# A change to a kernel

A Trainium2 kernel in raw Bass. Each change is traced through the code before it is run; then its result is given, and at the end why.

## The inputs

From the reference program:

~~~python
kernel_name = 'mk_adaln_d1_jaxref_r4_08cac4'
~~~

The reference program's inputs, by name, type and shape:

~~~text
L0_attn_X: float32 [2, 2048, 512]
L0_attn_S_n: float32 [2, 512]
L0_attn_W_Q: float32 [512, 512]
L0_attn_hh_b: float32 [512]
L0_attn_gn_weight: float32 [512]
L0_attn_gn_bias: float32 [512]
L0_ffn_lut: float32 [16]
L0_ffn_gate_idx: int32 [1376, 512]
L0_ffn_up_idx: int32 [1376, 512]
L0_ffn_down_idx: int32 [512, 1376]
L0_c: float32 [2, 512]
L0_wmod: float32 [512, 3072]
~~~

## The kernel

This version passes the check below. Parts that the changes do not touch are left out, as marked.

~~~python
from contextlib import ExitStack, contextmanager
import numpy as np
import concourse.bass as bass
from concourse import mybir
F32 = mybir.dt.float32
F16 = mybir.dt.float16
I32 = mybir.dt.int32
ALU = mybir.AluOpType
ACT = mybir.ActivationFunctionType
AX = mybir.AxisListType.X
RMAX = bass.bass_isa.ReduceOp.max
P = 128
BATCH, T, C = 2, 2048, 512
BLK = 512
A = BLK // P
K = C // P
NB = T // BLK
F = 1376
J = -(-F // P)
F_LAST = F - (J - 1) * P
GRP, GSZ = 32, 16
ROPE = 64
S = 2
G = BATCH * NB // S
LUT = 16
EPS = 1e-5
# ... lines 27 to 32 stand in the diff
        self.eng, self.sem, self.base, self.n = eng, sem, 0, 0
    def step(self, ins):
        ins.then_inc(self.sem, 1)
        self.n += 1
        self.eng.wait_ge(self.sem, self.base + self.n)
    @contextmanager
    def loop(self, first, end, per):
        start = self.base + self.n
        with self.eng.Fori(first, end) as i:
            self.base, self.n = start + (i - first) * per, 0
            yield i
            assert self.n == per, self.n
        self.base, self.n = start + (end - first) * per, 0
def reach(eng, sem, value):
    if not isinstance(value, int) or value > 0:
        eng.wait_ge(sem, value)
def build(nc, x, wq, hh_b, gn_w, gn_b, lut, idx, c_t, wmod, cos, sin, out):
    x2_dram = nc.dram_tensor("x2_dram", (BATCH, NB, P, A * C), F32, kind="Internal").ap()
    x_rows = x.rearrange("b (m p q) n -> b m p q n", p=P, q=A)
    x_toks = x.rearrange("b (m a p) n -> b m p a n", p=P, a=A)
    x2_rows = x2_dram.rearrange("b m p (q n) -> b m p q n", q=A)
    out_rows = out.rearrange("b (m p q) n -> b m p q n", p=P, q=A)
    with ExitStack() as ctx:
        def sb(name, shape, dt):
            return ctx.enter_context(nc.sbuf_tensor(name, shape, dt))
        def sem(name):
# ... lines 59 to 65 stand in the diff
        H = work[:, 0:A * C].rearrange("p (a n) -> p a n", a=A)
        hq_all = work[:, A * C:2 * A * C].bitcast(F16)
        hq = [hq_all[:, h * K * BLK:(h + 1) * K * BLK].rearrange("p (k n) -> p k n", k=K) for h in range(2)]
        R = [sb(f"R{i}", [P, A * C], F32) for i in range(2)]
        xa = sb("xa", [P, A, C], F32)
        h32 = sb("h32", [P, 2, BLK], F32)
        sq = sb("sq", [P, 2, BLK], F32)
        WQ = [sb(f"WQ{h}", [P, K, C], F16) for h in range(2)]
# ... lines 74 to 79 left out
        ident = sb("ident", [P, P], F32)
# ... lines 81 to 86 left out
        st = sb("st", [P, A, 6], F32)
        mv = sb("mv", [P, A, 2], F32)
        ls = sb("ls", [P, 5, A], F32)
        gs = sb("gs", [P, 4, A * GRP], F32)
        col = sb("col", [P, 16], F32)
        hd = sb("hd", [P, S, BLK], F32)
# ... lines 93 to 112 stand in the diff
        ln_stats = sem("ln_stats"); xn_ready = sem("xn_ready"); xt_ready = sem("xt_ready")
        h32_ready = sem("h32_ready"); hi_ready = sem("hi_ready"); lo_ready = sem("lo_ready")
# ... lines 115 to 121 stand in the diff
        block = ctx.enter_context(nc.Block())
        LN_A = [0, 1, 2, 3, 8, 9, 10, 11]
        LN_B = [4, 5, 6, 7, 12, 13, 14, 15]
        R_A = [0, 1, 2, 3, 6, 7, 8, 9]
# ... lines 126 to 135 stand in the diff
            def x2_of_block(b, q):
                return x2_dram.rearrange("b m p (q n) -> b q p m n", q=A)[b, q]
            sp.dma_start(cT[:], c_t).then_inc(const_in, 16)
            sp.dma_start(lutS[:], lut.partition_broadcast(P)).then_inc(const_in, 16)
            sp.dma_start(hhS[:], hh_b.partition_broadcast(P)).then_inc(const_in, 16)
            sp.dma_start(gnw[:], gn_w).then_inc(const_in, 16)
            sp.dma_start(gnb[:], gn_b).then_inc(const_in, 16)
            load_x(x_toks[0, 0], 0)
            wq_f32 = hid[0][:, 0:2 * K * C].bitcast(F32).rearrange("p (k n) -> p k n", k=K)
# ... lines 145 to 218 stand in the diff
            pool.wait_ge(id_zero, 1)
            nc.gpsimd.affine_select(out=ident[:], in_=ident[:], compare_op=ALU.not_equal, fill=1.0, base=0,
# ... lines 221 to 232 stand in the diff
                for k in range(K):
                    act.wait_ge(xt_ready, K * m + k + 1)
                    reach(act, lo_ready, K * m + max(k - 1, 0))
# ... lines 236 to 241 left out
                    nc.scalar.activation(dest[:, k], h32[:, k % 2], ACT.Copy).then_inc(hi_ready, 1)
            def tanh(n, a):
                act.wait_ge(pre_tanh, A * n + a + 1)
                nc.scalar.activation(H[:, a], H[:, a], ACT.Tanh, scale=c_isq).then_inc(tanh_ready, 1)
            def square(n, a):
                act.wait_ge(centered, A * n + a + 1)
                reach(act, sq_summed, A * n + max(a - 1, 0))
                nc.scalar.activation(sq[:, a % 2], H[:, a], ACT.Square).then_inc(squared, 1)
            def silu(g, j, s):
                u = (g * J + j) * S + s
                act.wait_ge(gu_ready, u + 1)
                reach(act, hd_ready, u - 1 if g or s else u)
                nc.scalar.activation(sg[:, s], bank(GU[2 * s]), ACT.Silu, scale=c_is).then_inc(silu_ready, 1)
            def hid_hi(g, j, s):
                u = (g * J + j) * S + s
# ... lines 257 to 316 stand in the diff
            steps = Steps(dve, dstep)
            step = steps.step
# ... lines 319 to 321 left out
            def rsqrt(x_, t_, y_):
                step(v.tensor_scalar(t_.bitcast(I32), x_.bitcast(I32), 1, None, ALU.logical_shift_right))
                step(v.tensor_scalar(y_.bitcast(I32), t_.bitcast(I32), -1.0, RSQRT_SEED, ALU.mult, ALU.add))
                for _ in range(3):
# ... lines 326 to 335 stand in the diff
                    ins = v.bn_aggr(mv[:, a], st[:, a])
                step(ins)
                reach(dve, xn_ready, m)
                step(v.tensor_scalar(ls[:, 0], mv[:, :, 1], EPS, None, ALU.add))
# ... lines 340 to 349 stand in the diff
                Q = bank(QY[a % 2])
                half = ROPE // 2
                at = (q * A + a) * half
# ... lines 353 to 378 left out
            def group_scale(n, b):
                dve.wait_ge(sq_summed, A * n + A)
                step(v.tensor_scalar(gs[:, 1], gs[:, 1], 1.0 / GSZ, EPS, ALU.mult, ALU.add))
                rsqrt(gs[:, 1], gs[:, 2], gs[:, 3])
                r = gs[:, 3].rearrange("p (a g) -> p a g", a=A)
                ga = vec[:, GA, :, b].unsqueeze(2).broadcast_to((P, A, GRP))
                step(v.tensor_tensor(r, r, ga, ALU.mult))
# ... lines 386 to 397 stand in the diff
                    v.scalar_tensor_tensor(Rk, bank(TB[k % 2]), gnw[:, k:k + 1], Rk, ALU.mult, ALU.add) \
                     .then_inc(x2_ready, 1)
            def group_norm(n, q):
# ... lines 401 to 427 stand in the diff
                dve.wait_ge(silu_ready, u + 1)
                v.scalar_tensor_tensor(hd[:, s], bank(GU[2 * s + 1]), c_kappa, sg[:, s], ALU.mult, ALU.mult) \
                 .then_inc(hd_ready, 1)
            def hid_lo(g, j, s):
                u = (g * J + j) * S + s
                dve.wait_ge(hid_hi_ready, u + 1)
                at = bass.ds((j * S + s) * BLK, BLK)
                v.tensor_tensor(hid[1][:, at], hd[:, s], hid[0][:, at], ALU.subtract).then_inc(hid_ready, 1)
# ... lines 436 to 492 left out
                .then_inc(vec_ready, 1)
            for b in range(BATCH):
# ... lines 495 to 574 stand in the diff
                        reach(pe, h32_ready, K * m)
                        reach(pe, x2_ready, K * a_blocks)
                    else:
# ... lines 578 to 584 stand in the diff
                reach(pe, o_ready, y_before)
                for a in range(A):
                    reach(pe, q_taken, A * n + max(a - 1, 0))
                    for k in range(K):
                        for i, (wp, hp) in enumerate(SPLIT):
                            ins = nc.tensor.matmul(bank(QY[a % 2]), hq[hp][:, k, a * P:(a + 1) * P], WQ[wp][:, k],
                                                   start=(k == 0 and i == 0), stop=(k == K - 1 and i == 2))
                    ins.then_inc(q_ready, 1)
            def transpose_g(n, m):
                pe.wait_ge(g_ready, n + 1)
                pe.wait_ge(h32_ready, K * (m + 1))
                for k in range(K):
                    if k >= 2:
                        pe.wait_ge(x2_ready, K * n + k - 1)
                    for a in range(A):
                        ins = nc.tensor.transpose(bank(TB[k % 2])[:, a * P:(a + 1) * P],
                                                  H[:, a, k * P:(k + 1) * P], ident[:])
                    ins.then_inc(gt_ready, 1)
            def gate_up(g, j, s):
                u = (g * J + j) * S + s
                reach(pe, hd_ready, u - 1 if g or s else u)
                for t in range(2):
                    for k in range(K):
                        for i, (wp, hp) in enumerate(SPLIT):
                            at = (2 * j + t) * BLK + k * P
                            ins = nc.tensor.matmul(bank(GU[2 * s + t]), W[wp][:, bass.ds(at, P)], h2[hp][:, s, k],
                                                   start=(k == 0 and i == 0), stop=(k == K - 1 and i == 2))
                ins.then_inc(gu_ready, 1)
            def down(g, s, q, par):
# ... lines 614 to 621 left out
                ins.then_inc(y_ready, 1)
            def mod_vec(sections, slot):
                for s in sections:
                    pe.wait_ge(mod_in[s], 16)
# ... lines 626 to 632 stand in the diff
                pe.wait_ge(mod_in[s], 16)
# ... lines 634 to 698 stand in the diff
    angle = np.arange(T, dtype=np.float32)[:, None] * inv_freq[None, :]
    lay = lambda a: np.ascontiguousarray(
# ... lines 701 to 718 left out
~~~

## The check

Each version is built for the chip and then run in the instruction-level simulator with its race detector on. The run must end, and the outputs must be finite and agree with the reference within bounds. A version can fail by a data race, a semaphore race, a deadlock, NaN or inf, wrong values, a read of memory that it has not written, or a refusal by the build. The simulator fills memory that was never written with NaN and refuses most reads of bytes that still belong to an earlier tile.

## Change 1, to the kernel above

~~~diff
--- before.py
+++ after.py
@@ -27,6 +27,8 @@
 RSQRT_SEED = float(0x5F3759DF)
 EXP1 = float(1 << 23)
 SA, CA, GA, SB, CB, GB = range(6)
+NCH = 3 * J
+AHEAD = 4
 SPLIT = ((0, 0), (0, 1), (1, 0))
 class Steps:
     def __init__(self, eng, sem):
@@ -59,7 +61,9 @@
             return ctx.enter_context(nc.semaphore(name))
         w_all = sb("w_all", [P, 2 * 3 * J * BLK], F16)
         W = [w_all[:, h * 3 * J * BLK:(h + 1) * 3 * J * BLK] for h in range(2)]
-        mod_w = w_all[:, 0:2 * 6 * K * C].bitcast(F32).rearrange("p (s k n) -> p s k n", s=6, k=K)
+        MOD_AT = (0, 8, 16, 24, NCH + 16, NCH + 24)
+        mod_w = [w_all[:, at * BLK:at * BLK + 2 * K * C].bitcast(F32).rearrange("p (k n) -> p k n", k=K)
+                 for at in MOD_AT]
         hid = [sb(f"hid{h}", [P, J * S * BLK], F16) for h in range(2)]
         h2 = [sb(f"h2_{h}", [P, S, K, BLK], F16) for h in range(2)]
         work = sb("work", [P, 2 * A * C], F32)
@@ -93,20 +97,30 @@
         ps = ctx.enter_context(nc.psum_tensor("ps", [P, 8 * BLK], F32))
         def bank(i):
             return ps[:, i * BLK:(i + 1) * BLK]
-        GU, TB, QY, MASK = (0, 1, 2, 3), (4, 5), (6, 7), (4, 5, 6)
-        idxb = [h32[:, i, :].bitcast(I32) for i in range(2)]
-        bit = [sq[:, i, :].bitcast(I32) for i in range(2)]
-        pairs = [work[:, :].rearrange("p (g n) -> p g n", n=BLK)[:, g, :] for g in range(8)], \
-                [R[g // 4][:, g % 4 * BLK:(g % 4 + 1) * BLK] for g in range(8)]
+        GU, TB, QY = (0, 1, 2, 3), (4, 5), (6, 7)
+        h2_flat = [h.rearrange("p s k n -> p (s k n)").bitcast(F32) for h in h2]
+        def part(t, i):
+            return t[:, i * BLK:(i + 1) * BLK]
+        class Scratch:
+            def __init__(self, idx, bit, mask, pairs):
+                self.idx, self.bit = [i.bitcast(I32) for i in idx], [b.bitcast(I32) for b in bit]
+                self.mask, self.pairs = [m.bitcast(I32) for m in mask], pairs
+        in_attn = Scratch([part(h2_flat[0], i) for i in (0, 1)], [part(h2_flat[0], i) for i in (2, 3)],
+                          [part(h2_flat[1], i) for i in (0, 1, 2)],
+                          [[part(hid[i][:, :].bitcast(F32), g) for g in range(8)] for i in range(2)])
+        in_ffn = Scratch([h32[:, i] for i in range(2)], [sq[:, i] for i in range(2)], [xa[:, i] for i in range(3)],
+                         [[part(work, g) for g in range(8)], [part(R[g // 4], g % 4) for g in range(8)]])
+        def scratch(early):
+            return in_attn if early else in_ffn
         (c_wqmax, c_wqall, c_sq, c_isq, c_s, c_is, c_sh, c_kappa, c_kappa2, c_e, c_tmp) = \
             (col[:, i:i + 1] for i in range(11))
-        x_in = sem("x_in"); rows_in = [sem("rows_in0"), sem("rows_in1")]
+        x_in = sem("x_in"); x_in_h = sem("x_in_h"); rows_in = [sem("rows_in0"), sem("rows_in1")]
         wq_in = sem("wq_in"); const_in = sem("const_in"); rope_in = sem("rope_in")
         mod_in = [sem(f"mod_in{s}") for s in range(6)]
         idx_in = [sem("idx_in0"), sem("idx_in1")]
         x2_out = sem("x2_out"); y_out = sem("y_out")
         id_zero = sem("id_zero"); id_ready = sem("id_ready"); wq_all = sem("wq_all")
-        dstep = sem("dstep"); astep = sem("astep")
+        dstep = sem("dstep")
         silu_c = sem("silu_c"); vec_mm = sem("vec_mm"); row_mm = sem("row_mm")
         vec_ready = sem("vec_ready"); row_ready = sem("row_ready")
         wq_max = sem("wq_max"); wq_ready = sem("wq_ready"); scales_ready = sem("scales_ready")
@@ -115,7 +129,7 @@
         q_ready = sem("q_ready"); q_taken = sem("q_taken"); pre_tanh = sem("pre_tanh"); tanh_ready = sem("tanh_ready")
         centered = sem("centered"); squared = sem("squared"); sq_summed = sem("sq_summed")
         g_ready = sem("g_ready"); gt_ready = sem("gt_ready"); x2_ready = sem("x2_ready")
-        bit_ready = sem("bit_ready"); pairs_ready = sem("pairs_ready"); w_built = sem("w_built")
+        idx_used = sem("idx_used"); bit_ready = sem("bit_ready"); w_hi = sem("w_hi"); pairs_ready = sem("pairs_ready"); w_built = sem("w_built")
         gu_ready = sem("gu_ready"); silu_ready = sem("silu_ready"); hd_ready = sem("hd_ready")
         hid_hi_ready = sem("hid_hi_ready"); hid_ready = sem("hid_ready")
         y_ready = sem("y_ready"); o_ready = sem("o_ready")
@@ -126,10 +140,14 @@
         R_D = [4, 5, 10, 11, 12, 13, 14, 15]
         @block.sync
         def _(sp):
-            def load_x(src, m):
-                reach(sp, xt_ready, 4 * m)
-                sp.dma_start(xa[:], src).then_inc(x_in, 16)
-            def load_rows(r, src, count):
+            def load_x(src, m, tile=xa):
+                reach(sp, xt_ready, K * m if tile is xa else 0)
+                sp.dma_start(tile[:], src).then_inc(x_in if tile is xa else x_in_h, 16)
+            def load_idx(w, par, early):
+                reach(sp, idx_used, w - 1)
+                sp.dma_start(scratch(early).idx[par], idx[w] if isinstance(w, int) else
+                             idx[bass.ds(w, 1)].squeeze(0)).then_inc(idx_in[par], 16)
+            def load_rows(r, src):
                 sp.dma_start(R[r].rearrange("p (q n) -> p q n", q=A), src).then_inc(rows_in[r], 16)
             def rows_of_block(b, q):
                 return x.rearrange("b (m p q) n -> b q p m n", p=P, q=A)[b, q]
@@ -145,74 +163,85 @@
             sp.dma_start(wq_f32, wq.rearrange("(k p) n -> p k n", p=P)).then_inc(wq_in, 16)
             mod_v = wmod.rearrange("(k p) (s n) -> s p k n", p=P, s=6)
             for s in (SA, CA, GA):
-                sp.dma_start(mod_w[:, s], mod_v[s]).then_inc(mod_in[s], 16)
+                sp.dma_start(mod_w[s], mod_v[s]).then_inc(mod_in[s], 16)
             sp.dma_start(cosT[:], cos).then_inc(rope_in, 16)
             sp.dma_start(sinT[:], sin).then_inc(rope_in, 16)
-            load_rows(0, rows_of_block(0, 0), 0)
+            load_rows(0, rows_of_block(0, 0))
             for s in (SB, CB, GB):
-                sp.dma_start(mod_w[:, s], mod_v[s]).then_inc(mod_in[s], 16)
+                sp.dma_start(mod_w[s], mod_v[s]).then_inc(mod_in[s], 16)
+            load_idx(0, 0, True)
+            load_idx(1, 1, True)
             for q in range(NB):
-                n = q
                 if q + 1 < NB:
-                    load_x(x_toks[0, q + 1], LN_A[n] + 1)
-                    reach(sp, x2_out, 16 * n)
-                    load_rows((n + 1) % 2, rows_of_block(0, q + 1), 0)
-                sp.wait_ge(x2_ready, K * (n + 1))
-                if n:
-                    sp.wait_ge(x2_out, 16 * n)
-                sp.dma_start(x2_of_block(0, q), R[n % 2].rearrange("p (q n) -> p q n", q=A)).then_inc(x2_out, 16)
+                    load_x(x_toks[0, q + 1], q + 1)
+                    reach(sp, x2_out, 16 * q)
+                    load_rows((q + 1) % 2, rows_of_block(0, q + 1))
+                for i in range(2, AHEAD + 2):
+                    if i == AHEAD + 1:
+                        sp.wait_ge(x2_ready, K * (q + 1))
+                        sp.dma_start(x2_of_block(0, q), R[q % 2].rearrange("p (q n) -> p q n", q=A)) \
+                          .then_inc(x2_out, 16)
+                    w = AHEAD * q + i
+                    if w < AHEAD * NB:
+                        load_idx(w, w % 2, True)
             sp.wait_ge(x2_out, 16 * NB)
-            for s in range(S + 1):
-                load_x(x2_rows[0, s], LN_B[s])
-            for w in range(2):
-                if w == 0:
-                    sp.wait_ge(lo_ready, K * (LN_B[S - 1] + 1))
-                sp.dma_start(idxb[w], idx[w]).then_inc(idx_in[w], 16)
-            with sp.Fori(1, (3 * J + 1) // 2) as i:
-                for w in range(2):
-                    sp.wait_ge(w_built, 2 * i + w - 1)
-                    sp.dma_start(idxb[w], idx[bass.ds(2 * i + w, 1)].squeeze(0)).then_inc(idx_in[w], 16)
+            load_x(x2_rows[0, 0], LN_B[0])
+            load_x(x2_rows[0, 1], LN_B[1], H)
+            sp.wait_ge(lo_ready, K * (LN_B[1] + 1))
+            for w in (AHEAD * NB, AHEAD * NB + 1):
+                load_idx(w, w % 2, False)
+            with sp.Fori(AHEAD * NB // 2 + 1, NCH // 2) as i:
+                for par in range(2):
+                    load_idx(2 * i + par, par, False)
+            load_idx(NCH - 1, 0, False)
             def load_ffn_block(blk):
                 load_x(x2_rows[blk // NB, blk % NB], LN_B[blk])
+            def out_rows_of(g, s, first):
+                blk = g * S + s
+                with sp.Fori(first, first + A // 2) as q:
+                    sp.wait_ge(o_ready, blk * A + q + 1)
+                    sp.dma_start(out_rows[blk // NB, blk % NB, :, bass.ds(q, 1), :].squeeze(1),
+                                 R[R_D[blk] % 2][:, bass.ds(q * C, C)]).then_inc(y_out, 16)
             def down_io(g):
-                b = g * S // NB
-                if g + 1 < G:
-                    load_ffn_block((g + 1) * S + 1)
                 for s in range(S):
-                    r = R_D[g * S + s]
-                    m = (g * S + s) % NB
-                    with sp.Fori(0, A) as q:
-                        d = (g * S + s) * A + q
-                        sp.wait_ge(o_ready, d + 1)
-                        sp.dma_start(out_rows[b, m, :, bass.ds(q, 1), :].squeeze(1),
-                                     R[r % 2][:, bass.ds(q * C, C)]).then_inc(y_out, 16)
-                    sp.wait_ge(y_out, 16 * (g * S + s + 1) * A)
+                    out_rows_of(g, s, 0)
+                    if g + 1 < G and s == 0:
+                        load_ffn_block((g + 1) * S + 1)
+                    if g == 0 and s == 1:
+                        load_x(x_toks[1, 0], LN_A[NB])
+                    if g == 1 and s == 1:
+                        load_ffn_block(3 * S)
+                    out_rows_of(g, s, A // 2)
             def load_down_rows(g, s):
-                b = g * S // NB
-                load_rows(R_D[g * S + s] % 2, x2_rows[b, (g * S + s) % NB], 0)
+                blk = g * S + s
+                if g >= 2:
+                    sp.wait_ge(y_out, 16 * A * (blk - 1))
+                load_rows(R_D[blk] % 2, x2_rows[blk // NB, blk % NB])
             for g in range(G):
+                if g == 0:
+                    sp.wait_ge(w_built, NCH)
+                    load_ffn_block(S)
                 if g == 1:
                     for q in range(NB):
                         n = NB + q
                         if q == 0:
-                            load_x(x_toks[1, 0], LN_A[n])
-                            load_rows(R_A[n] % 2, rows_of_block(1, 0), 0)
+                            sp.wait_ge(y_out, 16 * A * (S - 1))
+                            load_rows(R_A[n] % 2, rows_of_block(1, 0))
                         if q + 1 < NB:
                             load_x(x_toks[1, q + 1], LN_A[n] + 1)
+                            if q == 0:
+                                sp.wait_ge(y_out, 16 * A * S)
                             reach(sp, x2_out, 16 * n)
-                            load_rows(R_A[n + 1] % 2, rows_of_block(1, q + 1), 0)
+                            load_rows(R_A[n + 1] % 2, rows_of_block(1, q + 1))
                         sp.wait_ge(x2_ready, K * (n + 1))
-                        sp.wait_ge(x2_out, 16 * n)
-                        sp.dma_start(x2_of_block(1, q), R[R_A[n] % 2].rearrange("p (q n) -> p q n", q=A)).then_inc(x2_out, 16)
+                        sp.dma_start(x2_of_block(1, q), R[R_A[n] % 2].rearrange("p (q n) -> p q n", q=A)) \
+                          .then_inc(x2_out, 16)
                     sp.wait_ge(x2_out, 16 * BATCH * NB)
                     load_ffn_block(2 * S)
-                if g == 2:
-                    load_ffn_block(3 * S)
-                if g == 0:
-                    sp.wait_ge(w_built, 3 * J)
                 for s in range(S):
                     load_down_rows(g, s)
                 down_io(g)
+            sp.wait_ge(y_out, 16 * A * BATCH * NB)
         @block.gpsimd
         def _(pool):
             nc.gpsimd.memset(ident[:], 0.0).then_inc(id_zero, 1)
@@ -221,12 +250,42 @@
                                     pattern=[[-1, P]], channel_multiplier=1).then_inc(id_ready, 1)
             pool.wait_ge(wq_max, 1)
             nc.gpsimd.partition_all_reduce(c_wqall, c_wqmax, P, RMAX).then_inc(wq_all, 1)
+            def split_lo(m, hi, lo):
+                for k in range(K):
+                    pool.wait_ge(hi_ready, K * m + k + 1)
+                    nc.gpsimd.tensor_tensor(lo[:, k], h32[:, k % 2], hi[:, k], ALU.subtract).then_inc(lo_ready, 1)
+            def table_lo(w, par, early):
+                pool.wait_ge(w_hi, w + 1)
+                hi, lo = (W[h][:, bass.ds(w * BLK, BLK)] for h in range(2))
+                nc.gpsimd.tensor_tensor(lo, scratch(early).pairs[par][0], hi, ALU.subtract).then_inc(w_built, 1)
+            split_lo(0, hq[0], hq[1])
+            with pool.Fori(0, NB - 1) as q:
+                table_lo(AHEAD * q, 0, True)
+                split_lo(q + 1, hq[0], hq[1])
+                for i in range(1, AHEAD):
+                    table_lo(AHEAD * q + i, i % 2, True)
+            for w in range(AHEAD * (NB - 1), AHEAD * NB):
+                table_lo(w, w % 2, True)
+            for s in range(S):
+                split_lo(LN_B[s], h2[0][:, s], h2[1][:, s])
+            with pool.Fori(AHEAD * NB // 2, NCH // 2) as i:
+                for par in range(2):
+                    table_lo(2 * i + par, par, False)
+            table_lo(NCH - 1, 0, False)
+            for g in range(G):
+                if g == 1:
+                    split_lo(LN_A[NB], hq[0], hq[1])
+                    with pool.Fori(LN_A[NB] + 1, LN_A[2 * NB - 1] + 1) as m:
+                        split_lo(m, hq[0], hq[1])
+                if g + 1 < G:
+                    for s in range(S):
+                        split_lo(LN_B[(g + 1) * S + s], h2[0][:, s], h2[1][:, s])
         @block.scalar
         def _(act):
-            def norm(m):
+            def norm(m, x_=xa):
                 act.wait_ge(ln_stats, m + 1)
                 for a in range(A):
-                    ins = nc.scalar.activation(xa[:, a], xa[:, a], ACT.Identity,
+                    ins = nc.scalar.activation(x_[:, a], x_[:, a], ACT.Identity,
                                                bias=ls[:, 3, a:a + 1], scale=ls[:, 2, a:a + 1])
                 ins.then_inc(xn_ready, 1)
             def affine(m, scale, shift, b, dest, dest_free):
@@ -257,60 +316,84 @@
                 act.wait_ge(hd_ready, u + 1)
                 nc.scalar.activation(hid[0][:, bass.ds((j * S + s) * BLK, BLK)], hd[:, s], ACT.Copy) \
                   .then_inc(hid_hi_ready, 1)
-            def pair_tables(w, par):
+            def pair_tables(w, par, early):
                 act.wait_ge(bit_ready, w + 1)
                 reach(act, w_built, w - 1)
+                s_ = scratch(early)
                 for g in range(8):
-                    ins = nc.scalar.activation(pairs[par][g], bit[par], ACT.Identity,
+                    ins = nc.scalar.activation(s_.pairs[par][g], s_.bit[par], ACT.Identity,
                                                bias=lutS[:, 2 * g:2 * g + 1], scale=lutD[:, g:g + 1])
                 ins.then_inc(pairs_ready, 1)
+            def tanh_squares(n):
+                tanh(n, 0); tanh(n, 1); square(n, 0); tanh(n, 2)
+                square(n, 1); tanh(n, 3); square(n, 2); square(n, 3)
             act.wait_ge(const_in, 80)
             nc.scalar.activation(cT[:], cT[:], ACT.Silu).then_inc(silu_c, 1)
             act.wait_ge(vec_ready, 1)
-            with act.Fori(0, NB) as q:
-                norm(q)
-                affine(q, CA, SA, 0, hq[0], lambda: act.wait_ge(q_ready, A * q))
-                tanh(q, 0); tanh(q, 1); square(q, 0); tanh(q, 2)
-                square(q, 1); tanh(q, 3); square(q, 2); square(q, 3)
+            norm(0)
+            affine(0, CA, SA, 0, hq[0], lambda: None)
+            pair_tables(0, 0, True)
+            with act.Fori(0, NB - 1) as q:
+                norm(q + 1)
+                pair_tables(AHEAD * q + 1, 1, True)
+                tanh_squares(q)
+                affine(q + 1, CA, SA, 0, hq[0], lambda: act.wait_ge(q_ready, A * q + A))
+                for i in range(2, AHEAD + 1):
+                    pair_tables(AHEAD * q + i, i % 2, True)
+            w = AHEAD * (NB - 1)
+            pair_tables(w + 1, 1, True)
+            tanh_squares(NB - 1)
+            for i in range(2, AHEAD):
+                pair_tables(w + i, i % 2, True)
             act.wait_ge(vec_ready, 2)
+            act.wait_ge(w_built, AHEAD * NB)
             for s in range(S):
-                norm(LN_B[s])
+                norm(LN_B[s], H if s else xa)
                 affine(LN_B[s], CB, SB, 0, h2[0][:, s], lambda: None)
-            norm(LN_B[S])
-            for w in range(3):
-                pair_tables(w, w % 2)
-            with act.Fori(0, (J - 1) // 2) as it:
-                for jj in range(2):
-                    for t in range(3):
-                        w = 3 + 3 * jj + t
-                        pair_tables(6 * it + w, w % 2)
-                    j = 2 * it + jj
-                    silu(0, j, 0); silu(0, j, 1); hid_hi(0, j, 0); hid_hi(0, j, 1)
-            silu(0, J - 1, 0); silu(0, J - 1, 1); hid_hi(0, J - 1, 0); hid_hi(0, J - 1, 1)
+            first = AHEAD * NB
+            pair_tables(first, 0, False)
+            with act.Fori(0, (NCH - 1 - first) // 2) as j:
+                for s in range(S):
+                    silu(0, j, s)
+                    pair_tables(first + 2 * j + s + 1, (s + 1) % 2, False)
+                    hid_hi(0, j, s)
+            with act.Fori((NCH - 1 - first) // 2, J) as j:
+                for s in range(S):
+                    silu(0, j, s)
+                    hid_hi(0, j, s)
+            def gate_units(g, first, end):
+                with act.Fori(first, end) as j:
+                    for s in range(S):
+                        silu(g, j, s)
+                        hid_hi(g, j, s)
             for g in range(G):
                 if g == 1:
-                    with act.Fori(0, NB) as q:
+                    norm(LN_A[NB])
+                    gate_units(g, 0, 1)
+                    affine(LN_A[NB], CA, SA, 1, hq[0], lambda: None)
+                    gate_units(g, 1, 2)
+                    def attn_unit(q, i):
+                        j = 2 + 2 * q + i // S
+                        silu(g, j, i % S)
+                        hid_hi(g, j, i % S)
+                    with act.Fori(0, NB - 1) as q:
                         n, m = NB + q, LN_A[NB] + q
-                        norm(m)
-                        silu(g, 2 * q, 0); hid_hi(g, 2 * q, 0)
-                        affine(m, CA, SA, 1, hq[0], lambda: act.wait_ge(q_ready, A * n))
-                        silu(g, 2 * q, 1); hid_hi(g, 2 * q, 1)
-                        tanh(n, 0); tanh(n, 1); square(n, 0); tanh(n, 2)
-                        square(n, 1); tanh(n, 3); square(n, 2); square(n, 3)
-                        silu(g, 2 * q + 1, 0); hid_hi(g, 2 * q + 1, 0)
-                        silu(g, 2 * q + 1, 1); hid_hi(g, 2 * q + 1, 1)
-                if g > 0:
-                    if g + 1 < G:
-                        norm(LN_B[(g + 1) * S])
-                    with act.Fori(2 * NB if g == 1 else 0, J) as j:
-                        for s in range(S):
-                            silu(g, j, s)
-                            hid_hi(g, j, s)
+                        norm(m + 1)
+                        tanh_squares(n)
+                        attn_unit(q, 0)
+                        affine(m + 1, CA, SA, 1, hq[0], lambda: act.wait_ge(q_ready, A * n + A))
+                        for i in range(1, 2 * S):
+                            attn_unit(q, i)
+                    tanh_squares(2 * NB - 1)
+                    for i in range(2 * S):
+                        attn_unit(NB - 1, i)
+                    gate_units(g, 2 + 2 * NB, J)
+                if g > 1:
+                    gate_units(g, 0, J)
                 if g + 1 < G:
                     for s in range(S):
                         blk = (g + 1) * S + s
-                        if s:
-                            norm(LN_B[blk])
+                        norm(LN_B[blk])
                         affine(LN_B[blk], CB, SB, blk // NB, h2[0][:, s], lambda: None)
         @block.vector
         def _(dve):
@@ -326,10 +409,14 @@
                     step(v.tensor_tensor(t_, y_, y_, ALU.mult))
                     step(v.scalar_tensor_tensor(t_, t_, -0.5, x_, ALU.mult, ALU.mult))
                     step(v.scalar_tensor_tensor(y_, t_, 1.5, y_, ALU.add, ALU.mult))
-            def stats(m):
-                dve.wait_ge(x_in, 16 * m + 16)
+            def stats(m, x_=xa):
+                if x_ is xa:
+                    late = not isinstance(m, int) or m > LN_B[1]
+                    dve.wait_ge(x_in, 16 * m + (0 if late else 16))
+                else:
+                    dve.wait_ge(x_in_h, 16)
                 for a in range(A):
-                    ins = v.bn_stats(st[:, a], xa[:, a])
+                    ins = v.bn_stats(st[:, a], x_[:, a])
                 step(ins)
                 alone()
                 for a in range(A):
@@ -340,10 +427,6 @@
                 rsqrt(ls[:, 0], ls[:, 1], ls[:, 2])
                 v.scalar_tensor_tensor(ls[:, 3], mv[:, :, 0], -1.0, ls[:, 2], ALU.mult, ALU.mult) \
                  .then_inc(ln_stats, 1)
-            def split_lo(m, hi, lo):
-                for k in range(K):
-                    dve.wait_ge(hi_ready, K * m + k + 1)
-                    v.tensor_tensor(lo[:, k], h32[:, k % 2], hi[:, k], ALU.subtract).then_inc(lo_ready, 1)
             def rope_relu(n, q, a):
                 reach(dve, pre_tanh, A * n + a)
                 dve.wait_ge(q_ready, A * n + a + 1)
@@ -386,12 +469,13 @@
                 Hg = H.rearrange("p a (g e) -> p (a g) e", e=GSZ)
                 v.tensor_tensor(Hg, Hg, gs[:, 3].unsqueeze(2).broadcast_to((P, A * GRP, GSZ)), ALU.mult) \
                  .then_inc(g_ready, 1)
-            def residual(n, b, r, loads):
+            def rows_ready(n, b, r, loads):
                 dve.wait_ge(rows_in[r], 16 * loads)
                 for k in range(K):
                     Rk = R[r][:, k * C:(k + 1) * C]
                     ins = v.scalar_tensor_tensor(Rk, gaB[:, b], gnb[:, k:k + 1], Rk, ALU.mult, ALU.add)
                 step(ins)
+            def residual(n, r):
                 for k in range(K):
                     Rk = R[r][:, k * C:(k + 1) * C]
                     dve.wait_ge(gt_ready, K * n + k + 1)
@@ -401,27 +485,26 @@
                 rope_relu(n, q, 0); rope_relu(n, q, 1); center(n, 0); rope_relu(n, q, 2)
                 center(n, 1); sum_squares(n, 0); rope_relu(n, q, 3); center(n, 2)
                 sum_squares(n, 1); center(n, 3); sum_squares(n, 2); sum_squares(n, 3)
-            def low_bit(w, par, count):
-                dve.wait_ge(idx_in[par], 16 * count)
-                v.tensor_scalar(bit[par], idxb[par], 1, None, ALU.bitwise_and).then_inc(bit_ready, 1)
-            def build_chunk(w, par, slot, nxt):
+            def low_bit(w, par, early):
+                dve.wait_ge(idx_in[par], 16 * ((w - par) // 2 + 1) if isinstance(w, int) else 8 * (w - par) + 16)
+                s_ = scratch(early)
+                v.tensor_scalar(s_.bit[par], s_.idx[par], 1, None, ALU.bitwise_and).then_inc(bit_ready, 1)
+            def build_chunk(w, par, early, more=True):
+                s_ = scratch(early)
                 for i in range(3):
-                    ins = v.tensor_scalar(bank(MASK[i]).bitcast(I32), idxb[par], 2 << i, None, ALU.bitwise_and)
-                if nxt is not None:
-                    step(ins)
-                    low_bit(*nxt)
-                else:
-                    step(ins)
+                    ins = v.tensor_scalar(s_.mask[i], s_.idx[par], 2 << i, None, ALU.bitwise_and)
+                ins.then_inc(idx_used, 1)
+                if more:
+                    low_bit(w + 1, 1 - par, early)
+                dve.wait_ge(idx_used, w + 1)
                 dve.wait_ge(pairs_ready, w + 1)
-                g = pairs[par]
+                g = s_.pairs[par]
                 for level, span in ((0, 1), (1, 2), (2, 4)):
                     alone()
                     for at in range(0, 8, 2 * span):
-                        ins = v.copy_predicated(g[at], bank(MASK[level]).bitcast(I32), g[at + span])
+                        ins = v.copy_predicated(g[at], s_.mask[level], g[at + span])
                     step(ins)
-                hi, lo = (W[h][:, bass.ds(slot * BLK, BLK)] for h in range(2))
-                step(v.tensor_scalar(hi, g[0], 1.0, None, ALU.mult))
-                v.tensor_tensor(lo, g[0], hi, ALU.subtract).then_inc(w_built, 1)
+                v.tensor_scalar(W[0][:, bass.ds(w * BLK, BLK)], g[0], 1.0, None, ALU.mult).then_inc(w_hi, 1)
             def hidden(g, j, s):
                 u = (g * J + j) * S + s
                 reach(dve, hid_ready, u - 1 if g or s else u)
@@ -495,80 +578,96 @@
                 dve.wait_ge(row_mm, b + 1)
                 step(gate_of(gaB[:, b], bank(GU[b]), hd[:, 0], hd[:, 1]))
             dve.wait_ge(rope_in, 32)
-            stats_steps, per_rope, per_center = 14, 2, 2
-            per_a = 14 + 4 * 2 + 4 * 2 + 13 + 1
-            with steps.loop(0, NB // 2, 2 * per_a) as it:
-                for half in range(2):
-                    q = 2 * it + half
-                    split_lo(q, hq[0], hq[1])
-                    group_norm(q, q)
-                    group_scale(q, 0)
-                    residual(q, 0, half, it + 1)
+            low_bit(0, 0, True)
+            def attn_block(q, half, last):
+                w = AHEAD * q
+                if not last:
                     stats(q + 1)
+                build_chunk(w, 0, True)
+                group_norm(q, q)
+                group_scale(q, 0)
+                build_chunk(w + 1, 1, True)
+                rows_ready(q, 0, half, (q - half) // 2 + 1)
+                residual(q, half)
+                for i in range(2, AHEAD):
+                    build_chunk(w + i, i % 2, True, not last or i + 1 < AHEAD)
+            attn_block(0, 0, False)
+            attn_block(1, 1, False)
+            attn_block(2, 0, False)
+            attn_block(3, 1, True)
             dve.wait_ge(vec_mm, 2)
             v.tensor_copy(vec[:, SB], vps[:, SB])
             v.tensor_scalar(vec[:, CB], vps[:, CB], 1.0, None, ALU.add).then_inc(vec_ready, 1)
             for b in range(BATCH):
                 dve.wait_ge(row_mm, BATCH + b + 1)
                 step(gate_of(gbB[:, b], bank(GU[2 + b]), hd[:, 0], hd[:, 1]))
-            split_lo(LN_B[0], h2[0][:, 0], h2[1][:, 0])
-            stats(LN_B[1])
-            split_lo(LN_B[1], h2[0][:, 1], h2[1][:, 1])
-            stats(LN_B[S])
-            def slot_of(j, t):
-                return 2 * j + t if t < 2 else 2 * J + j
-            low_bit(0, 0, 1)
-            for w in range(3):
-                build_chunk(w, w % 2, slot_of(0, w), (w + 1, (w + 1) % 2, (w + 1) // 2 + 1))
-            with steps.loop(0, (J - 1) // 2, 6 * 5) as it:
-                for jj in range(2):
-                    for t in range(3):
-                        w = 3 + 3 * jj + t
-                        build_chunk(6 * it + w, w % 2, slot_of(2 * it + 1 + jj, t),
-                                    (6 * it + w + 1, (w + 1) % 2, 3 * it + (w + 1) // 2 + 1))
-                    j = 2 * it + jj
-                    hidden(0, j, 0); hidden(0, j, 1); hid_lo(0, j, 0); hid_lo(0, j, 1)
+            stats(LN_B[0])
+            stats(LN_B[1], H)
+            first = AHEAD * NB
+            low_bit(first, 0, False)
+            def tables_unit(j, s, lo):
+                build_chunk(first + 2 * j + s, s % 2, False)
+                hidden(0, j, s)
+                if lo:
+                    hid_lo(0, j - (1 - s), 1 - s)
+            tables_unit(0, 0, False)
+            tables_unit(0, 1, True)
+            with steps.loop(1, (NCH - 1 - first) // 2, 6) as j:
+                for s in range(S):
+                    tables_unit(j, s, True)
+            build_chunk(NCH - 1, 0, False, False)
             for h in range(2):
-                ins = v.memset(W[h][F_LAST:P, (3 * J - 1) * BLK:], 0.0)
+                if h:
+                    dve.wait_ge(w_built, NCH)
+                ins = v.memset(W[h][F_LAST:P, (NCH - 1) * BLK:], 0.0)
             ins.then_inc(w_built, 1)
-            hidden(0, J - 1, 0); hidden(0, J - 1, 1); hid_lo(0, J - 1, 0); hid_lo(0, J - 1, 1)
+            with steps.loop((NCH - 1 - first) // 2, J, 0) as j:
+                for s in range(S):
+                    hidden(0, j, s)
+                    hid_lo(0, j - (1 - s), 1 - s)
+            hid_lo(0, J - 1, 1)
+            def gate_units(g, first, end):
+                with steps.loop(first, end, 0) as j:
+                    for s in range(S):
+                        hidden(g, j, s)
+                        hid_lo(g, j, s)
             for g in range(G):
                 b = g * S // NB
                 if g == 1:
                     stats(LN_A[NB])
-                    with steps.loop(0, NB // 2, 2 * (4 * 2 + 4 * 2 + 13 + 1 + 14)) as it:
-                        for half in range(2):
-                            q = 2 * it + half
-                            n, m = NB + q, LN_A[NB] + q
-                            hidden(g, 2 * q, 0); hid_lo(g, 2 * q, 0)
-                            split_lo(m, hq[0], hq[1])
-                            hidden(g, 2 * q, 1); hid_lo(g, 2 * q, 1)
-                            group_norm(n, q)
-                            hidden(g, 2 * q + 1, 0); hid_lo(g, 2 * q + 1, 0)
-                            group_scale(n, 1)
-                            hidden(g, 2 * q + 1, 1); hid_lo(g, 2 * q + 1, 1)
-                            residual(n, 1, half, 3 + it + 1)
+                    gate_units(g, 0, 2)
+                    def attn_unit(q, i):
+                        j = 2 + 2 * q + i // S
+                        hidden(g, j, i % S)
+                        hid_lo(g, j, i % S)
+                    def attn_block(q, half, last):
+                        n, m = NB + q, LN_A[NB] + q
+                        if not last:
                             stats(m + 1)
-                if g > 0:
-                    if g == 2:
-                        stats(LN_B[(g + 1) * S])
-                    with steps.loop(2 * NB if g == 1 else 0, J, 0) as j:
-                        for s in range(S):
-                            hidden(g, j, s)
-                            hid_lo(g, j, s)
+                        group_norm(n, q)
+                        attn_unit(q, 0)
+                        group_scale(n, 1)
+                        rows_ready(n, 1, half, (R_A[NB] + q - half) // 2 + 1)
+                        attn_unit(q, 1)
+                        residual(n, half)
+                        attn_unit(q, 2)
+                        attn_unit(q, 3)
+                    for q in range(NB):
+                        attn_block(q, q % 2, q == NB - 1)
+                    gate_units(g, 2 + 2 * NB, J)
+                if g > 1:
+                    gate_units(g, 0, J)
                 for s in range(S):
                     blk, nxt = g * S + s, (g + 1) * S + s
                     if g + 1 < G:
-                        split_lo(LN_B[nxt], h2[0][:, s], h2[1][:, s])
-                        if s + 1 < S:
-                            stats(LN_B[nxt + 1])
+                        stats(LN_B[nxt])
                     dve.wait_ge(rows_in[R_D[blk] % 2], 16 * (R_D[blk] // 2 + 1))
                     with steps.loop(0, A // 2, 2) as i:
                         for par in range(2):
                             down_out(g, s, 2 * i + par, b, par)
         @block.tensor
         def _(pe):
-            def transpose_x(m, a_blocks):
+            def transpose_x(m, a_blocks, x_=xa):
                 pe.wait_ge(xn_ready, m + 1)
                 for k in range(K):
                     if k < 2:
@@ -578,7 +677,7 @@
                         pe.wait_ge(h32_ready, K * m + k - 1)
                     for a in range(A):
                         ins = nc.tensor.transpose(bank(TB[k % 2])[:, a * P:(a + 1) * P],
-                                                  xa[:, a, k * P:(k + 1) * P], ident[:])
+                                                  x_[:, a, k * P:(k + 1) * P], ident[:])
                     ins.then_inc(xt_ready, 1)
             def project(n, m, y_before):
                 pe.wait_ge(lo_ready, K * (m + 1))
@@ -626,7 +725,7 @@
                     for kb in range(K):
                         at = (slot(s) * K + kb) * BATCH
                         for k in range(K):
-                            ins = nc.tensor.matmul(bank(QY[1])[:, at:at + BATCH], mod_w[:, s, k, kb * P:(kb + 1) * P],
+                            ins = nc.tensor.matmul(bank(QY[1])[:, at:at + BATCH], mod_w[s][:, k, kb * P:(kb + 1) * P],
                                                    cT[:, k], start=k == 0, stop=k == K - 1)
                 ins.then_inc(vec_mm, 1)
             def mod_row(s, first):
@@ -634,65 +733,81 @@
                 for b in range(BATCH):
                     for k in range(K):
                         ins = nc.tensor.matmul(bank(GU[first + b]), cT[:, k, b:b + 1].broadcast_to((P, P)),
-                                               mod_w[:, s, k], start=k == 0, stop=k == K - 1)
+                                               mod_w[s][:, k], start=k == 0, stop=k == K - 1)
                     ins.then_inc(row_mm, 1)
             pe.wait_ge(silu_c, 1)
             pe.wait_ge(id_ready, 1)
             mod_vec((SA, CA, GA), lambda s: s)
             mod_row(GA, 0)
             pe.wait_ge(wq_ready, 1)
-            with pe.Fori(0, NB) as q:
-                transpose_x(q, q)
+            transpose_x(0, 0)
+            with pe.Fori(0, NB - 1) as q:
                 project(q, q, 0)
-                transpose_g(q, q)
+                transpose_x(q + 1, q)
+                transpose_g(q, q + 1)
+            project(NB - 1, NB - 1, 0)
+            transpose_g(NB - 1, NB - 1)
             pe.wait_ge(q_taken, A * NB)
             mod_vec((SB, CB), lambda s: s)
             mod_row(GB, 2)
             pe.wait_ge(vec_ready, 2)
             transpose_x(LN_B[0], NB)
-            transpose_x(LN_B[1], NB)
             for g in range(G):
                 if g == 0:
-                    pe.wait_ge(lo_ready, K * (LN_B[1] + 1))
-                    with pe.Fori(0, J) as j:
-                        pe.wait_ge(w_built, 3 * j + 2)
+                    for s in range(S):
+                        if s:
+                            transpose_x(LN_B[s], NB, H)
+                        pe.wait_ge(lo_ready, K * (LN_B[s] + 1))
+                        gate_up(g, 0, s)
+                    with pe.Fori(1, J) as j:
+                        pe.wait_ge(w_built, 2 * j + 2)
                         for s in range(S):
                             gate_up(g, j, s)
-                    pe.wait_ge(w_built, 3 * J + 1)
+                    pe.wait_ge(w_built, NCH + 1)
+                else:
+                    pe.wait_ge(lo_ready, K * (LN_B[S * g + 1] + 1))
                 if g == 1:
-                    pe.wait_ge(lo_ready, K * (LN_B[S * g + 1] + 1))
-                    with pe.Fori(0, NB) as q:
+                    for s in range(S):
+                        gate_up(g, 0, s)
+                    transpose_x(LN_A[NB], NB)
+                    for s in range(S):
+                        gate_up(g, 1, s)
+                    def attn_block(q, last):
                         n, m = NB + q, LN_A[NB] + q
-                        gate_up(g, 2 * q, 0)
-                        transpose_x(m, n)
-                        gate_up(g, 2 * q, 1)
                         project(n, m, A * S * g)
-                        gate_up(g, 2 * q + 1, 0)
-                        gate_up(g, 2 * q + 1, 1)
-                        transpose_g(n, m)
-                if g > 0:
-                    pe.wait_ge(lo_ready, K * (LN_B[S * g + 1] + 1))
-                    with pe.Fori(2 * NB if g == 1 else 0, J) as j:
+                        gate_up(g, 2 + 2 * q, 0)
+                        if not last:
+                            transpose_x(m + 1, n)
+                        gate_up(g, 2 + 2 * q, 1)
+                        gate_up(g, 3 + 2 * q, 0)
+                        transpose_g(n, m if last else m + 1)
+                        gate_up(g, 3 + 2 * q, 1)
+                    with pe.Fori(0, NB - 1) as q:
+                        attn_block(q, False)
+                    attn_block(NB - 1, True)
+                    for s in range(S):
+                        gate_up(g, J - 1, s)
+                if g > 1:
+                    with pe.Fori(0, J) as j:
                         for s in range(S):
                             gate_up(g, j, s)
                 pe.wait_ge(hid_ready, (g + 1) * J * S)
                 for s in range(S):
-                    nxt = (g + 1) * S + s
+                    down(g, s, 0, 0)
+                    down(g, s, 1, 1)
                     if g + 1 < G:
-                        transpose_x(LN_B[nxt], NB if g < 1 else 2 * NB)
-                    with pe.Fori(0, A // 2) as i:
-                        down(g, s, 2 * i, 0)
-                        down(g, s, 2 * i + 1, 1)
+                        transpose_x(LN_B[(g + 1) * S + s], NB if g < 1 else 2 * NB)
+                    down(g, s, 2, 0)
+                    down(g, s, 3, 1)
 _INS = {"x": "L0_attn_X", "wq": "L0_attn_W_Q", "hh_b": "L0_attn_hh_b", "lut": "L0_ffn_lut", "wmod": "L0_wmod"}
 def chunks(gate_idx, up_idx, down_idx):
     def padded(a):
         return np.concatenate([a, np.zeros((J * P - F,) + a.shape[1:], a.dtype)])
     def by_channel(a):
         return padded(a).reshape(J, P, K, P).transpose(0, 3, 2, 1)
-    down = padded(np.ascontiguousarray(down_idx.T)).reshape(J, P, K, P)
-    parts = [by_channel(gate_idx), by_channel(up_idx), down]
-    order = np.stack([a.reshape(J, P, BLK) for a in parts], axis=1).reshape(3 * J, P, BLK)
-    return np.concatenate([order, np.zeros((1, P, BLK), order.dtype)])
+    down = padded(np.ascontiguousarray(down_idx.T)).reshape(J, P, K * P)
+    gate_up = np.stack([by_channel(gate_idx), by_channel(up_idx)], axis=1).reshape(2 * J, P, BLK)
+    return np.concatenate([gate_up, down])
 def rope_tables():
     e = (np.arange(0, ROPE, 2, dtype=np.float32) / np.float32(ROPE)).astype(np.float64)
     inv_freq = (1 / (np.float64(10000) ** e).astype(np.float32)).astype(np.float32)
~~~

### Trace

1. The diff, in order.
- Constants: NCH = 33 and AHEAD = 4 are added.
- `mod_w` becomes six views of w_all at chunk offsets (0, 8, 16, 24, 49, 57).
- `Scratch` sets give idx, bit, mask and pairs buffers. The early set is in h2 and hid. The late set is in h32, sq, xa, work and R. The masks leave PSUM.
- Semaphores x_in_h, idx_used and w_hi come; astep goes.
- SP: idx loads interleave with attention, block 5 is loaded into H, and output and row loads are rearranged.
- Pool: takes over `split_lo` and the low half of the tables.
- ACT: pair_tables run inside attention.
- DVE: chunks 0..15 are built in attention and 16..32 beside the gate units; the padding memset changes.
- PE: one block of look-ahead.
- Host: chunks are ordered gate/up 0..21, then down 22..32.

2. Does the early building overwrite modulation weights still needed? Each view spans 2·4·512 = 4096 F16 columns, that is 8 chunks: SA 0-7, CA 8-15, GA 16-23, SB 24-31, CB 49-56, GB 57-64. Early chunks 0..15 write W[0] chunks 0-15 and W[1] chunks 33-48. Only SA and CA are hit. PE reads them in the first `mod_vec`, and DVE has its results before `low_bit(0, 0, True)`. GA, SB, CB and GB go only under chunks 16..32, after `dve.wait_ge(row_mm, BATCH + b + 1)`. Clear.

3. Do the scratch views fit? h2_flat is 4096/2 = 2048 F32 columns, four parts; idx 0,1 and bit 2,3 fit, and the three masks fit in the other. hid has 11·2·512/2 = 5632 F32 columns and the pairs need 4096. All are SBUF, so Pool touches no PSUM. The Pool subtract has F32 and F16 inputs in SBUF, and the Trainium skill forbids that engine PSUM.

4. Index loads. Early: w = 0, 1, then 4q+2..4q+5, giving 2..15. Late: 16, 17, `Fori(9, 16)` giving 18..31, then 32. All 33 rows are loaded, matching the host array without its old spare row. Slot reuse: `reach(sp, idx_used, w - 1)` asks that chunk w-2's masks are done. For w = 2 it asks 1, which chunk 0 gives. `low_bit` waits 8·(w-par)+16: w = 18 gives 160, the tenth load of that parity. Consistent.

5. Can attention deadlock? Block q = 0: DVE does stats(1), chunk 0 (pairs come from the ACT prologue), then group_norm(0). ACT does norm(1), then pair_tables(1), whose bit came in chunk 0, then tanh_squares(0), then affine(1). Pool does table_lo(0), then split_lo(1), which feeds affine's `lo_ready`. PE does project(0), transpose_x(1), then transpose_g(0), which waits h32_ready 8 from affine(1). Residual then gives x2_ready 4 and releases SP to load index 5, needed by low_bit(5) in chunk 4. Middle trip q = 1 shifts by four: index 6 needs idx_used 5, given by chunk 4, and low_bit(6) sits in chunk 5. Last trip q = 3: chunk 15 has `more` False and index 16 is not loaded early. No cycle.

6. Late scratch: who frees it? xa holds block 4 until transpose_x(4), and H holds block 5. SP waits `lo_ready, K * (LN_B[1] + 1)` = 24 before index 16, and low_bit(16) waits on that load, so the masks in xa and indices in h32 come after all their readers. pair_tables(16), writing work, follows affine(5), which has waited on PE's transposes. R's stores ended at x2_out 64. x_in: block 5 uses x_in_h, so block 6 is the sixth xa load, 96 = 16·6, as `late` says. Ordered.

7. The gate loop: chunks 16+2j+s for j = 0..7 end at 31, with 32 after it; three steps each, six per trip, matching `steps.loop(1, 8, 6)`. hidden at u = 1 waits hid_ready 0 and at u = 2 waits 1, which hid_lo(0,0) gave at u = 1. The lag matches.

8. The padding memset. Chunk 32 ends with
`v.tensor_scalar(W[0][:, bass.ds(w * BLK, BLK)], ...).then_inc(w_hi, 1)`,
which makes w_hi 33. Pool waits `pool.wait_ge(w_hi, w + 1)` = 33 and then runs `tensor_tensor(lo, pairs, hi, ALU.subtract)` with hi = W[0] columns 16384..16895 on all 128 partitions. F_LAST = 1376 - 1280 = 96. DVE next issues, for h = 0, `v.memset(W[0][96:128, 32*512:], 0.0)`, the same columns on partitions 96..127. Does a wait lie between? `dve.wait_ge(w_built, NCH)` stands under `if h:`, so it comes after the h = 0 memset and guards only W[1].

9. Could anything else order the two? The memset of W[0] increments nothing, and Pool takes only w_hi 33 from DVE, raised by the instruction before the memset. DVE takes nothing from Pool between build_chunk(32) and that memset. In `build_chunk`, the waits idx_used 33 and pairs_ready 33 both precede the hi write, and pairs_ready 33 came from ACT after w_built 31, so it covers only earlier tables. The old code did both halves on DVE, and the `hid_hi_ready` waits of its `hid_lo` calls between table and memset held this order; the Trainium skill describes the engines as independent processors joined only by semaphores. Pool's read and DVE's write of the same bytes are unordered on every schedule. Values would survive, since W[1]'s rows are zeroed afterwards, but the race stands.

10. The rest, briefly. w_built cannot pass 33 early through the memset, because its increment sits on the h = 1 memset behind the wait. PE's `wait_ge(w_built, NCH + 1)` covers both memsets. For batch 1, R_A[4] = 6 gives (6-0)//2+1 = 4 loads of R[0], matching uses 0, 2, 4, 6. `load_down_rows` for g ≥ 2 waits for stores up to block blk-2.

11. Forecast: attention and the index pipeline should hold. The one fault found, present on every run, is the W[0] padding memset against Pool's read of W[0] chunk 32, which the race detector should report.

Verdict before the run: it fails with a data race (chance of passing: 6 in 100).

### Result

The version deadlocked.

~~~text
DeadlockException: Deadlock detected!
simulate(): machine quiescent with 5 timeline(s) still parked — deadlock:
  Core 0: DVE waits for an instruction of its own.
  The program has branches, so an instruction said to be still to come may never run.
  Core 0: DVE is stuck at I-2910 (RegisterAlu, just before kernel.py:512): hid_ready (Sem154) is 1 and must be >= 2. DVE I-2918 (TensorTensor, kernel.py:518) would add 1, but comes 4 instructions after this wait, on the same engine; 28 more instructions would add to it.
  Core 0: PE is stuck at I-7540 (FusedRegOps, just before kernel.py:709): hd_ready (Sem152) is 2 and must be >= 4. DVE I-2912 (TensorScalarPtr, kernel.py:512) would add 1, but comes 1 instruction after I-2910, where DVE is stuck; 27 more instructions would add to it.
  Core 0: PL is stuck at I-7467 (FusedRegOps, just before kernel.py:260): w_hi (Sem147) is 19 and must be >= 20. DVE I-2907 (TensorScalarPtr, kernel.py:507) adds 1 on each pass of its loop, and DVE is stuck in that loop at I-2910; 2 more instructions would add to it.
  Core 0: SP is stuck at I-7426 (FusedRegOps, just before kernel.py:148): idx_used (Sem145) is 19 and must be >= 20. DVE I-2863 (TensorScalarPtr, kernel.py:495) adds 1 on each pass of its loop, and DVE is stuck in that loop at I-2910; 2 more instructions would add to it.
  Core 0: ACT is stuck at I-7473 (FusedRegOps, just before kernel.py:317): hd_ready (Sem152) is 2 and must be >= 3. DVE I-2912 (TensorScalarPtr, kernel.py:512) would add 1, but comes 1 instruction after I-2910, where DVE is stuck; 27 more instructions would add to it.
~~~

## Trying a fix

DVE stops in hidden(0, 1, 0): u is 2, and `u - 1 if g or s else u` asks hid_ready 2. The new lag has run only hid_lo(0, 0, 0), so it is 1; hid_lo(0, 0, 1) follows this wait. PE, PL, SP and ACT starve behind DVE. Reuse of hd[:, s] needs only unit u-2, count u-1, which the lag supplies; relaxing hidden keeps the lag. The silu and gate_up twins await hd_ready from earlier hiddens and are satisfiable. Two further faults are mended: step 9's W[0] memset needs w_built 33 first, and partial y_out waits (64 of 128, 192 of 256, 320 of 384) can count later stores' increments across DMA engines, so they must ask for all issued stores.

~~~diff
--- before.py
+++ after.py
@@ -216,5 +216,5 @@
                 blk = g * S + s
                 if g >= 2:
-                    sp.wait_ge(y_out, 16 * A * (blk - 1))
+                    sp.wait_ge(y_out, 16 * A * S * g)
                 load_rows(R_D[blk] % 2, x2_rows[blk // NB, blk % NB])
             for g in range(G):
@@ -226,5 +226,5 @@
                         n = NB + q
                         if q == 0:
-                            sp.wait_ge(y_out, 16 * A * (S - 1))
+                            sp.wait_ge(y_out, 16 * A * S)
                             load_rows(R_A[n] % 2, rows_of_block(1, 0))
                         if q + 1 < NB:
@@ -508,5 +508,5 @@
             def hidden(g, j, s):
                 u = (g * J + j) * S + s
-                reach(dve, hid_ready, u - 1 if g or s else u)
+                reach(dve, hid_ready, u - 1)
                 dve.wait_ge(silu_ready, u + 1)
                 v.scalar_tensor_tensor(hd[:, s], bank(GU[2 * s + 1]), c_kappa, sg[:, s], ALU.mult, ALU.mult) \
@@ -617,7 +617,6 @@
                     tables_unit(j, s, True)
             build_chunk(NCH - 1, 0, False, False)
+            dve.wait_ge(w_built, NCH)
             for h in range(2):
-                if h:
-                    dve.wait_ge(w_built, NCH)
                 ins = v.memset(W[h][F_LAST:P, (NCH - 1) * BLK:], 0.0)
             ins.then_inc(w_built, 1)
~~~

At j = 1 the wait becomes 1, and each later unit finds exactly u-1. In group 0 only the integer unit 0 gives a negative count, which reach skips. Pool reaches w_built 33 without needing the memset, and every store that the enlarged y_out waits count is already issued, so none of them can block. The remaining risk is a fault in the never-reached second batch or in left-out lines such as down_out. Chance of passing: 69 in 100.

The patched version passed the check.

The pass bears out the `hidden` count: the second batch now runs. The memset and `y_out` hunks were never run alone, so neither is proven. The patch cures the deadlock and, not run on a chip, keeps the early tables and the lag. The sentence that each later unit finds exactly u-1 holds for group 0 only: from group 1 on each `hid_lo` follows its own `hidden`, so u increments come before unit u's wait. The patch orders more than the reuse needs: a slot's row load waits for both blocks' stores, where one semaphore per slot would spare that; DVE waits for Pool before unit 16, which a memset after the late loop would avoid.

## Why change 1 failed

A wait on a count that only the waiting engine raises may ask only for increments that the engine has issued before it, those of earlier trips of a loop included; the rule comes from the code. Before the change both `hidden` calls and both `hid_lo` calls of one j were issued before the next j, so even the stricter branch was met. A chip would hang too: the Trainium skill's TensorE page gives VectorE a strict FIFO queue.

Two more rules come from the code, though no run reported either fault. A write must be ordered after another engine's last read of the same bytes, by a wait or a chain of waits; before the change DVE did both halves, and its `hid_hi_ready` waits used to hold the order of table and memset. And a partial count names the finished DMAs only if no increment it leaves out can come early. Block s = 1's stores are issued before the wait and, over several DMA engines, are not ordered after block s = 0's. The old SP code waited for all of a block's stores before the next block's.

The trace in hindsight. The forecast was right that the version fails but wrong about the kind: a deadlock, not a data race. Step 7 failed at "at u = 2 waits 1". It assumed u - 1 for every unit; substituting g = 0, s = 0, j = 1 in the printed wait would have shown the stop. The late loop from j = 8 has the same shortfall: 16 wanted, 15 given.

Steps 8 and 9 found an ordering gap that looks real by the code, but the run stopped before chunk 32, so it was not reached. The patched version puts the wait before both memsets.

Step 10 was too quick in letting `load_down_rows` wait "for stores up to block blk-2". For blk = 4, block 3's stores may already add to the same semaphore, so the count does not identify the finished stores. No run showed this fault; the patched version waits for every store issued.

To carry over. When a change delays a producer by one unit on the same engine, evaluate every branch of the consumer's wait expression at the first looped trip and count the increments issued before it.
